# A change to a kernel

A Trainium2 kernel in Tile. Each change is traced through the code before it is run; then its result is given, and at the end why.

## The inputs

From the reference program:

~~~python
kernel_name = 'mk_macaron_d1_jaxref_r2_50e679'
~~~

The reference program's inputs, by name, type and shape:

~~~text
L0_attn_x: float32 [4, 4096, 512]
L0_attn_qkv_w: float32 [1536, 512]
L0_attn_qkv_b: float32 [1536]
L0_attn_rpb: float32 [16, 25]
L0_attn_proj_w: float32 [512, 512]
L0_attn_proj_b: float32 [512]
L0_ffn_weight: float32 [512, 512]
L0_ffn_bias: float32 [512]
~~~

## The kernel

This version passes the check below.

~~~python
from contextlib import ExitStack
import concourse.bass as bass
import concourse.tile as tile
from concourse import mybir
from concourse.masks import make_identity
from concourse._compat import with_exitstack
F32 = mybir.dt.float32
F16 = mybir.dt.float16
BF16 = mybir.dt.bfloat16
I32 = mybir.dt.int32
F8 = mybir.dt.float8e4
AF = mybir.ActivationFunctionType
ALU = mybir.AluOpType
AX = mybir.AxisListType
PSUM = bass.MemoryType.PSUM
DRAM = bass.MemoryType.DRAM
P = 128
HEADS = 16
NK = 13
NS = NK // 2
QN = 30
KN = QN + NK - 1
QR = 32
KV = 3 * KN
GROUP = 4
GT = GROUP * P
MAXB = 18
PSB = 6
RING = 8 * P
QB = 32
Q_MAX = 7.5
Q_EPS = 1e-30
LN_EPS = 1e-5
F8_SCALE = 64.0
BELOW_ONE = 1.0 - 2.0 ** -24
MASKED = -1e38
XS = 4.0
PS = 1024.0
QO, KO, VO, PO, FO = 0, 512, 1024, 1536, 2048
@with_exitstack
def macaron_kernel(
    ctx: ExitStack,
    tc: tile.TileContext,
    x: bass.AP,
    qkv_w: bass.AP,
    qkv_b: bass.AP,
    rpb: bass.AP,
    proj_w: bass.AP,
    proj_b: bass.AP,
    ffn_w: bass.AP,
    ffn_b: bass.AP,
    out: bass.AP,
):
    nc = tc.nc
    n_batch, length, dim = x.shape
    xf = x.rearrange("b l c -> (b l) c")
    of = out.rearrange("b l c -> (b l) c")
    KC = dim // P
    D = dim // HEADS
    NB = dim // QB
    NREL = 2 * NK - 1
    NT = n_batch * length // P
    NG = length // GT
    QSCALE = D ** -0.5
    assert D == QB == 32 and KC == 4 and rpb.shape == (HEADS, NREL) and length % GT == 0
    const = ctx.enter_context(tc.tile_pool(name="const", bufs=1))
    dram = ctx.enter_context(tc.tile_pool(name="dram", bufs=2, space=DRAM))
    ps_m = ctx.enter_context(tc.tile_pool(name="ps_m", bufs=3, space=PSUM))
    ps_s = ctx.enter_context(tc.tile_pool(name="ps_s", bufs=1, space=PSUM))
    ps_v = ctx.enter_context(tc.tile_pool(name="ps_v", bufs=1, space=PSUM))
    xp = ctx.enter_context(tc.tile_pool(name="xp", bufs=20))
    yp = ctx.enter_context(tc.tile_pool(name="yp", bufs=1))
    sm = ctx.enter_context(tc.tile_pool(name="sm", bufs=2))
    q8p = ctx.enter_context(tc.tile_pool(name="q8p", bufs=1))
    hlp = ctx.enter_context(tc.tile_pool(name="hlp", bufs=1))
    xtp = ctx.enter_context(tc.tile_pool(name="xtp", bufs=3))
    x2p = ctx.enter_context(tc.tile_pool(name="x2p", bufs=2))
    vtp = ctx.enter_context(tc.tile_pool(name="vtp", bufs=2))
    ident = const.tile([P, P], F32, name="ident")
    make_identity(nc, ident)
    nudge = const.tile([P, 1], F32, name="nudge")
    nc.gpsimd.memset(nudge, -(2.0 ** -28) * (1 + 2.0 ** -10))
    least = const.tile([P, 2 * NB], F32, name="least")
    nc.vector.memset(least, F8_SCALE * XS * Q_EPS)
    p_scale = const.tile([P, MAXB], F32, name="p_scale")
    nc.vector.memset(p_scale, PS)
    minus_half = const.tile([P, 2], F32, name="minus_half")
    nc.gpsimd.memset(minus_half, -0.5)
    wt = const.tile([P, 2, KC, 5 * dim], F16, name="wt")
    half_ffn_b = const.tile([P, dim], F32, name="half_ffn_b")
    after_b = const.tile([P, dim], F32, name="after_b")
    qk_b = const.tile([P, 2, KC], F32, name="qk_b")
    coef = const.tile([P, 4], F32, name="coef")
    cf, cp, alpha = coef[:, 0:1], coef[:, 1:2], coef[:, 2:3]
    table = const.tile([P, 3, KC, KN], F32, name="table")
    halo = const.tile([P, KC, 2, 2, KN], F16, name="halo")
    def bc(t, n):
        return t.unsqueeze(2).to_broadcast([t.shape[0], t.shape[1], n])
    def blocks(t):
        return t.rearrange("p (n q) -> p n q", q=QB)
    def tie_to_lower(t):
        nc.vector.scalar_tensor_tensor(t, t, BELOW_ONE, t, ALU.mult, ALU.min)
        ti = t.bitcast(I32)
        nc.vector.tensor_scalar(ti, ti, 1, None, ALU.bitwise_or)
    def product(pm, lhs, rhs):
        n = 0
        for a, b in ((0, 1), (1, 0), (0, 0)):
            for c in range(KC):
                nc.tensor.matmul(
                    pm, lhs(a, c), rhs(b, c), start=(n == 0), stop=(n == 3 * KC - 1)
                )
                n += 1
    slots = {}
    def begin(slot, stage, rank=5):
        slots.setdefault(slot, []).append((rank, stage))
    def run_slot(slot):
        for _, stage in sorted(slots.pop(slot, ()), key=lambda e: e[0]):
            for n, rank in stage:
                begin(slot + n, stage, rank)
                break
    xs, ys = {}, {}
    def load(t):
        xs[t] = xp.tile([P, dim], F32, tag="x", name=f"x{t}")
        nc.sync.dma_start(out=xs[t], in_=xf[t * P : (t + 1) * P, :])
    def statistics(t, which, mv):
        st = sm.tile([P, 6], F32, tag=f"st{which}", name=f"st{which}_{t}")
        nc.vector.bn_stats(st, xs[t])
        nc.vector.bn_aggr(mv, st)
    def factors(t, which, mv, n=1):
        rs = sm.tile([P, n], F32, tag=f"rs{which}{n}", name=f"rs{which}_{t}")
        nc.gpsimd.tensor_scalar(
            rs, mv[:, :n, 1], XS ** -2, LN_EPS * XS ** -2, ALU.mult, ALU.add
        )
        nc.gpsimd.tensor_tensor(rs, rs, minus_half[:, :n], ALU.pow)
        nb = sm.tile([P, n], F32, tag=f"nb{which}{n}", name=f"nb{which}_{t}")
        if n == 1:
            nc.gpsimd.tensor_scalar(nb, mv[:, 0, 0:1], rs, -1.0, ALU.mult, ALU.mult)
        else:
            nc.gpsimd.tensor_tensor(nb, mv[:, :n, 0], rs, ALU.mult)
            nc.gpsimd.tensor_scalar(nb, nb, -1.0, None, ALU.mult)
        return rs, nb
    def high(y, hl):
        nc.scalar.copy(hl[:, :, 0, :], y)
    def low(y, hl, dst):
        nc.vector.tensor_tensor(hl[:, :, 1, :], y, hl[:, :, 0, :], ALU.subtract)
        nc.sync.dma_start_transpose(out=dst, in_=hl.rearrange("p u s k -> p (u s k)"))
    together = {}
    def enlist(slot, t, which):
        together.setdefault(slot, ([], []))[0].append((t, which))
    def moments(slot, t, which):
        tiles, mv = together[slot]
        if not mv:
            mv.append(sm.tile([P, 2, 2], F32, tag="mv", name=f"mv{slot}"))
        statistics(t, which, mv[0][:, tiles.index((t, which)), :])
    def quantised_norms(slot):
        tiles, mv = together.pop(slot)
        n = len(tiles)
        rs, nb = factors(slot, "q", mv[0], n)
        yield 1, 1
        y = yp.tile([P, 2, dim], F32, tag="yq", bufs=2, name=f"yq{slot}")[:, :n]
        for u, (t, _) in enumerate(tiles):
            nc.scalar.activation(
                y[:, u], xs[t], AF.Identity, bias=nb[:, u : u + 1], scale=rs[:, u : u + 1]
            )
        yield 1, 1
        yb = y.rearrange("p u (n q) -> p (u n) q", q=QB)
        sc = sm.tile([P, 2 * NB], F32, tag="sc", name=f"sc{slot}")[:, : n * NB]
        nc.vector.tensor_reduce(sc, yb, AX.X, ALU.max, apply_absolute_value=True)
        nc.vector.scalar_tensor_tensor(
            sc, sc, F8_SCALE / Q_MAX, least[:, : n * NB], ALU.mult, ALU.max
        )
        r = sm.tile([P, 2 * NB], F32, tag="r", name=f"r{slot}")[:, : n * NB]
        nc.vector.reciprocal(r, sc)
        yield 1, 1
        nc.gpsimd.tensor_tensor(yb, yb, bc(r, QB), ALU.mult)
        yield 1, 1
        q8 = q8p.tile([P, 2, dim], F8, tag="q8", name=f"q8_{slot}")[:, :n]
        nc.scalar.activation(q8, y, AF.Identity, bias=nudge, saturate=False)
        yield 1, 3
        nc.gpsimd.tensor_tensor(
            yb, q8.rearrange("p u (n q) -> p (u n) q", q=QB), bc(sc, QB), ALU.mult
        )
        yield 1, 3
        hl = hlp.tile([P, 2, 2, dim], F16, tag="hlq", name=f"hlq{slot}")[:, :n]
        high(y, hl)
        yield 1, 1
        xT = xtp.tile([P, 2, 2, KC, P], F16, tag="xT", name=f"xT{slot}")
        low(y, hl, xT[:, :n].rearrange("p u s c q -> p (u s c) q"))
        for u, (t, _) in enumerate(tiles):
            ys[t] = xT[:, u]
    def ffn(t, which):
        xT = ys.pop(t)
        pm = ps_m.tile([P, dim], F32, tag="mm", name=f"pm{which}_{t}")
        product(
            pm, lambda s, c: xT[:, s, c, :], lambda s, c: wt[:, s, c, FO : FO + dim]
        )
        yield 1, 8
        nc.vector.scalar_tensor_tensor(xs[t], pm, cf, xs[t], ALU.mult, ALU.add)
    def first_half(t):
        yield from ffn(t, "f1")
        mv = sm.tile([P, 1, 2], F32, tag="mvn2", name=f"mvn2_{t}")
        statistics(t, "n2", mv[:, 0, :])
        yield 2, 2
        rs, nb = factors(t, "n2", mv)
        yield 1, 2
        y = yp.tile([P, 1, dim], F32, tag="yn2", bufs=1, name=f"yn2_{t}")
        nc.scalar.activation(y[:, 0], xs[t], AF.Identity, bias=nb, scale=rs)
        hl = hlp.tile([P, 1, 2, dim], F16, tag="hln2", name=f"hln2_{t}")
        high(y, hl)
        yield 1, 2
        g, i = divmod(t, GROUP)
        if i == 0:
            x2[g] = x2p.tile([P, 2, KC, GROUP, P], F16, tag="x2", name=f"x2_{g}")
        low(y, hl, x2[g][:, :, :, i, :].rearrange("p s c q -> p (s c) q"))
    x2 = {}
    v_dram = {}
    def values(t):
        g, i = divmod(t, GROUP)
        b, in_batch = divmod(t * P, length)
        if in_batch == 0:
            v_dram[b] = dram.tile([2, length, dim], F16, tag="vd", name=f"vd{b}")
        xg = x2[g]
        pm = ps_m.tile([P, dim], F32, tag="mm", name=f"pmv_{t}")
        product(pm, lambda s, c: xg[:, s, c, i, :], lambda s, c: wt[:, s, c, VO : VO + dim])
        yield 1, 7
        vt = vtp.tile([P, 2, dim], F16, tag="vt", name=f"vt{t}")
        nc.scalar.copy(vt[:, 0, :], pm)
        nc.vector.tensor_tensor(vt[:, 1, :], pm, vt[:, 0, :], ALU.subtract)
        nc.sync.dma_start(
            out=v_dram[b][:, in_batch : in_batch + P, :].rearrange("s l c -> l s c"), in_=vt
        )
    n_blocks = -(-length // QN)
    def span(j):
        q0 = min(j * QN, length - QN)
        return q0, min(max(q0 - NS, 0), length - KN)
    def kind(j):
        return 1 if j == 0 else 2 if j == n_blocks - 1 else 0
    def late(j):
        return QR - QN if j == n_blocks - 1 else 0
    group_blocks = []
    done = 0
    for g in range(NG):
        first = done
        while done < n_blocks and span(done)[1] + KN <= (g + 1) * GT:
            done += 1
        assert done - first <= MAXB
        group_blocks.append((first, done))
    assert done == n_blocks
    n_items = n_batch * NG * KC
    qk, probs, stacks = {}, {}, {}
    def item_of(m):
        g, c = divmod(m, KC)
        return g // NG, g % NG, c
    def project_qk(m):
        b, g, c = item_of(m)
        xg = x2[b * NG + g]
        t = qkp.tile([P, 2, 2, KN + GT], F16, tag="qk", name=f"qk{m}")
        qk[m] = t
        pms = []
        def project(s):
            pm = ps_m.tile([P, GT], F32, tag="mm", name=f"pmqk{s}_{m}")
            pms.append(pm)
            o = (QO, KO)[s] + c * P
            product(
                pm,
                lambda a, kc: wt[:, a, kc, o : o + P],
                lambda a, kc: xg[:, a, kc].rearrange("p i q -> p (i q)"),
            )
        def put_high(s):
            bias = qk_b[:, s, c : c + 1]
            nc.scalar.activation(t[:, s, 0, KN:], pms[s], AF.Identity, bias=bias)
        def put_low(s):
            bias = qk_b[:, s, c : c + 1]
            nc.vector.scalar_tensor_tensor(
                t[:, s, 1, KN:], pms[s], bias, t[:, s, 0, KN:], ALU.add, ALU.subtract
            )
        project(0)
        yield 1, 5
        project(1)
        put_high(0)
        if g > 0:
            nc.scalar.copy(t[:, :, :, :KN], halo[:, c])
        yield 1, 6
        put_low(0)
        put_high(1)
        if c == KC - 1:
            del x2[b * NG + g]
        yield 1, 0
        put_low(1)
        yield 2, 8
        if g + 1 < NG:
            nc.scalar.copy(halo[:, c], t[:, :, :, GT:])
    def load_stack(b, g, pair):
        j0, j1 = group_blocks[g]
        st = vsp.tile([P, MAXB, 2 * P], F16, tag="vs", name=f"vs{b}_{g}_{pair}")
        stacks[b, g, pair] = st
        vd = v_dram[b]
        runs = []
        for j in range(j0, j1):
            k0 = span(j)[1]
            if runs and k0 == runs[-1][1] + runs[-1][2] * QN:
                runs[-1][2] += 1
            else:
                runs.append([j - j0, k0, 1])
        for r, s in enumerate((0, 0, 1)):
            for i, k0, n in runs:
                nc.sync.dma_start(
                    out=st[r * KN : (r + 1) * KN, i : i + n, :],
                    in_=bass.AP(
                        vd.tensor, vd.offset + (s * length + k0) * dim + pair * 2 * P,
                        [[dim, KN], [QN * dim, n], [1, 2 * P]],
                    ),
                )
    def softmax(m):
        b, g, c = item_of(m)
        j0, j1 = group_blocks[g]
        n = j1 - j0
        t = qk.pop(m)
        ps = ps_s.tile([P, 3, 2, 256], F32, tag="s", name=f"ps{m}")
        for i in range(n):
            q0, k0 = (KN + at - g * GT for at in span(j0 + i))
            q0 -= late(j0 + i)
            u, w = divmod(i, PSB)
            for part, sides in ((0, 2), (1, 1)):
                for h in range(4):
                    rows = slice(h * D, (h + 1) * D)
                    nc.tensor.matmul(
                        ps[rows, u, :sides, w * KN : (w + 1) * KN],
                        t[rows, 0, part, q0 : q0 + QR], t[rows, 1, :sides, k0 : k0 + KN],
                        start=part == 0, stop=part == 1,
                    )
        def pieces(i, e):
            while i < e:
                u, w = divmod(i, PSB)
                whole = max((e - i) // PSB, 1) if w == 0 else 1
                f = min(e, (u + whole) * PSB)
                yield slice(u, u + whole), slice(w, w + (f - i) // whole)
                i = f
        yield 1, 9
        sf = sfp.tile([P, MAXB, KN], F32, tag="sf", name=f"sf{m}")
        s4 = sf.rearrange("p (u w) k -> p u w k", w=PSB)
        p4 = ps[:, :, :, : PSB * KN].rearrange("p u a (w k) -> p a u w k", k=KN)
        first = 1 if kind(j0) == 1 else 0
        last = n - (1 if kind(j1 - 1) == 2 else 0)
        for i, e in ((0, first), (first, last), (last, n)):
            for u, w in pieces(i, e):
                o = s4[:, u, w, :]
                bias = table[:, kind(j0 + i), c, :].unsqueeze(1).unsqueeze(1).to_broadcast(o.shape)
                nc.vector.tensor_tensor(o, p4[:, 0, u, w, :], bias, ALU.add)
        for u, w in pieces(0, n):
            o = s4[:, u, w, :]
            nc.vector.tensor_tensor(o, o, p4[:, 1, u, w, :], ALU.add)
        yield 5, 2
        s = sf[:, :n, :]
        top = sm.tile([P, MAXB], F32, tag="top", name=f"top{m}")
        nc.vector.tensor_reduce(top[:, :n], s, AX.X, ALU.max)
        yield 1, 4
        nc.gpsimd.tensor_tensor(s, s, bc(top[:, :n], KN), ALU.subtract)
        yield 1, 9
        nc.scalar.activation(s, s, AF.Exp, scale=alpha)
        yield 1, 4
        total = sm.tile([P, MAXB], F32, tag="total", name=f"total{m}")
        nc.vector.tensor_reduce(total[:, :n], s, AX.X, ALU.add)
        nc.vector.reciprocal(total[:, :n], total[:, :n])
        nc.vector.tensor_tensor(total[:, :n], total[:, :n], p_scale[:, :n], ALU.mult)
        yield 1, 4
        nc.gpsimd.tensor_tensor(s, s, bc(total[:, :n], KN), ALU.mult)
        yield 2, 8
        p = p_tile
        ph = p[:, :n, :KN]
        nc.scalar.copy(ph, s)
        nc.scalar.copy(p[:, :n, 2 * KN : KV], ph)
        yield 1, 4
        nc.gpsimd.tensor_tensor(p[:, :n, KN : 2 * KN], s, ph, ALU.subtract)
        pT = ptp.tile([P, MAXB, P], F16, tag="pT", name=f"pT{m}")
        nc.sync.dma_start_transpose(out=pT[:, :n, :], in_=p[:, :n, :].rearrange("p n k -> p (n k)"))
        probs[m] = pT
    def attend(m):
        b, g, c = item_of(m)
        j0, j1 = group_blocks[g]
        n = j1 - j0
        pT = probs.pop(m)
        st = stacks[b, g, c // 2]
        col = (c % 2) * P
        per = n if n * QN <= 512 else -(-n // 2)
        pv = ps_v.tile([P, 2, 512], F32, tag="v", name=f"pv{m}")
        for i in range(n):
            u, w = divmod(i, per)
            r = late(j0 + i)
            for h in range(4):
                nc.tensor.matmul(
                    pv[h * D : (h + 1) * D, u, w * QN : (w + 1) * QN],
                    st[:KV, i, col + h * D : col + (h + 1) * D],
                    pT[:KV, i, h * QR + r : h * QR + r + QN],
                    start=True, stop=True,
                )
        runs = []
        for i in range(n):
            u, w = divmod(i, per)
            q0 = b * length + (j0 + i) * QN
            skip = b * length + span(j0 + i)[0]
            skip = q0 - skip
            at, q, e = w * QN + skip, q0, QN - skip
            while e:
                k = min(e, (q // RING + 1) * RING - q)
                r = runs[-1] if runs else None
                if r and r[0] == u and r[1] + r[3] == at and q % RING:
                    r[3] += k
                else:
                    runs.append([u, at, q, k])
                at, q, e = at + k, q + k, e - k
        if c % 2 == 1:
            del stacks[b, g, c // 2]
        yield 1, 0
        for u, at, q, k in runs:
            r = q % RING
            nc.scalar.activation(
                ring[:, 0, c, r : r + k], pv[:, u, at : at + k], AF.Copy, scale=1.0 / PS
            )
        yield 1, 0
        for u, at, q, k in runs:
            r = q % RING
            nc.vector.scalar_tensor_tensor(
                ring[:, 1, c, r : r + k], pv[:, u, at : at + k], 1.0 / PS, ring[:, 0, c, r : r + k],
                ALU.mult, ALU.subtract,
            )
    def project_out(t, slot):
        r = t * P % RING
        pm = ps_m.tile([P, dim], F32, tag="mm", name=f"pmo_{t}")
        product(
            pm, lambda s, c: ring[:, s, c, r : r + P], lambda s, c: wt[:, s, c, PO : PO + dim]
        )
        yield 1, 8
        nc.vector.scalar_tensor_tensor(xs[t], pm, cp, xs[t], ALU.mult, ALU.add)
        moments(slot, t, "n3")
    def second_half(t):
        yield from ffn(t, "f2")
        nc.sync.dma_start(out=of[t * P : (t + 1) * P, :], in_=xs.pop(t))
    STEP = 7
    F1, V, QK, SC, PV, OUT, F2 = 6, 2 * STEP + 1, 5 * STEP + 3, 6 * STEP, 8 * STEP + 3, 13 * STEP + 2, 12
    def add_bias(t, b):
        nc.gpsimd.tensor_tensor(xs[t], xs[t], b, ALU.add)
    def one(f, *args):
        f(*args)
        return
        yield
    free = (n_items - 1) * STEP + PV + 3
    for t in range(NT):
        k = t * STEP
        begin(k - 18, one(load, t), 0)
        enlist(k - 10, t, "n1")
        begin(k - 11, one(moments, k - 10, t, "n1"), 1)
        begin(k + F1, first_half(t))
        begin(k + V, values(t))
        begin(k + F1 - 1, one(add_bias, t, half_ffn_b), 8)
        at = k + OUT
        if at > free:
            at = free + 4 * ((at - free) // STEP)
        begin(at - 5, one(add_bias, t, after_b), 8)
        enlist(at + 2, t, "n3")
        begin(at, project_out(t, at + 2))
        begin(at + F2 - 6, one(add_bias, t, half_ffn_b), 8)
        begin(at + F2, second_half(t))
    for slot in together:
        begin(slot, quantised_norms(slot), 1)
    for m in range(n_items):
        k = m * STEP
        begin(k + QK, project_qk(m))
        begin(k + SC, softmax(m), 6)
        begin(k + PV, attend(m), 6)
    for n in range(n_batch * NG):
        k = n * GROUP * STEP
        b, g = divmod(n, NG)
        begin(k + 6 * STEP, one(load_stack, b, g, 0), 9)
        begin(k + 8 * STEP, one(load_stack, b, g, 1), 9)
    with tc.tile_pool(name="setup", bufs=1) as sp, tc.tile_pool(name="scratch", bufs=2) as scr:
        fw = sp.tile([P, KC, dim], F32, name="fw")
        b12 = sp.tile([3 * KC, P], F32, name="b12")
        rp = sp.tile([HEADS, NREL + 2 * (QR - 1)], F32, name="rp")
        for o in range(KC):
            nc.sync.dma_start(out=fw[:, o, :], in_=ffn_w[o * P : (o + 1) * P, :])
        nc.scalar.dma_start(out=half_ffn_b, in_=ffn_b.partition_broadcast(P))
        nc.scalar.dma_start(out=after_b, in_=proj_b.partition_broadcast(P))
        nc.scalar.dma_start(out=b12, in_=qkv_b.rearrange("(c p) -> c p", p=P))
        nc.gpsimd.memset(rp, 0.0)
        nc.scalar.dma_start(out=rp[:, QR - 1 : QR - 1 + NREL], in_=rpb)
        rows = {}
        sq = sp.tile([P, 5 * KC], F32, name="sq")
        first = min(slots)
        for slot in range(first, first + 2 * STEP, STEP):
            run_slot(slot)
        chunks = (8, 9, 10, 11, 0, 4, 1, 5, 2, 6, 3, 7, 12, 13, 14, 15)
        for o in chunks:
            w, i = (qkv_w, o) if o < 3 * KC else (proj_w, o - 3 * KC)
            rows[o] = xp.tile([P, dim], F32, tag="x", name=f"rows{o}")
            nc.sync.dma_start(out=rows[o], in_=w[i * P : (i + 1) * P, :])
        for o in (*range(4 * KC, 5 * KC), *chunks):
            src = fw[:, o - 4 * KC, :] if o >= 4 * KC else rows[o]
            junk = scr.tile([P, dim], BF16, tag="junk", name=f"junk{o}")
            nc.scalar.activation(junk, src, AF.Square, accum_out=sq[:, o : o + 1])
        ptb = ps_m.tile([P, 512], F32, tag="mm", name="ptb")
        nc.tensor.transpose(ptb[:, : 3 * KC], b12, ident[: 3 * KC, : 3 * KC])
        bT = sp.tile([P, 3 * KC], F32, name="bT")
        nc.vector.tensor_copy(bT, ptb[:, : 3 * KC])
        b2 = sp.tile([P, 3 * KC], F32, name="b2")
        nc.vector.scalar_tensor_tensor(b2, bT, 2.0 ** -8, bT, ALU.mult, ALU.mult)
        nc.vector.tensor_tensor(sq[:, : 3 * KC], sq[:, : 3 * KC], b2, ALU.add)
        top5 = sp.tile([P, 5], F32, name="top5")
        up = sp.tile([P, 5], F32, name="up")
        down = sp.tile([P, 5], F32, name="down")
        def powers(lo, hi):
            w = hi - lo
            nc.vector.tensor_reduce(
                top5[:, lo:hi], sq[:, lo * KC : hi * KC].rearrange("p (m c) -> p m c", c=KC),
                AX.X, ALU.max,
            )
            ptn = ps_m.tile([P, 512], F32, tag="mm", name=f"ptn{lo}")
            nc.tensor.transpose(ptn[:w, :P], top5[:, lo:hi], ident)
            most = sp.tile([w, 1], F32, name=f"most{lo}")
            nc.vector.tensor_reduce(most, ptn[:w, :P], AX.X, ALU.max)
            diag = sp.tile([w, w], F32, name=f"diag{lo}")
            nc.vector.tensor_scalar(diag, ident[:w, :w], most, 2.0, ALU.mult, ALU.mult)
            ones_w = sp.tile([w, P], F32, name=f"ones{lo}")
            nc.gpsimd.memset(ones_w, 1.0)
            pb = ps_m.tile([P, 512], F32, tag="mm", name=f"pb{lo}")
            nc.tensor.matmul(pb[:, :w], ones_w, diag, start=True, stop=True)
            e = sp.tile([P, w], I32, name=f"e{lo}")
            nc.vector.tensor_copy(e.bitcast(F32), pb[:, :w])
            nc.vector.tensor_scalar(e, e, 23, None, ALU.logical_shift_right)
            nc.vector.tensor_scalar(e, e, 131, None, ALU.add)
            nc.vector.tensor_scalar(e, e, 1, None, ALU.logical_shift_right)
            nc.vector.tensor_scalar(e, e, 97, None, ALU.max)
            u, d = up[:, lo:hi].bitcast(I32), down[:, lo:hi].bitcast(I32)
            nc.vector.tensor_scalar(u, e, -1, 264, ALU.mult, ALU.add)
            nc.vector.tensor_scalar(u, u, 23, None, ALU.logical_shift_left)
            nc.vector.tensor_scalar(d, e, -10, None, ALU.add)
            nc.vector.tensor_scalar(d, d, 23, None, ALU.logical_shift_left)
        powers(4, 5)
        nc.vector.tensor_scalar(cf, down[:, 4:5], 0.5 / XS, None, ALU.mult)
        nc.gpsimd.tensor_scalar(half_ffn_b, half_ffn_b, 0.5, None, ALU.mult)
        def put_weights(o, hl):
            return nc.sync.dma_start_transpose(
                out=wt.rearrange("p s c o -> p (s c) o")[:, :, o * P : (o + 1) * P],
                in_=hl.rearrange("p s k -> p (s k)"),
            )
        def small(name):
            return sp.tile([P, KC * NB], F32, name=name)
        w_abs, w_sc, w_hi, w_lo, w_r = (
            small(s) for s in ("w_abs", "w_sc", "w_hi", "w_lo", "w_r")
        )
        def split_scale():
            nc.vector.tensor_scalar(
                w_hi.bitcast(I32), w_sc.bitcast(I32), -4096, None, ALU.bitwise_and
            )
            nc.vector.tensor_tensor(w_lo, w_sc, w_hi, ALU.subtract)
        for o in range(KC):
            nc.vector.tensor_reduce(
                w_abs[:, o * NB : (o + 1) * NB], blocks(fw[:, o, :]), AX.X, ALU.max,
                apply_absolute_value=True,
            )
        nc.vector.tensor_scalar(w_sc, w_abs, 1.0 / Q_MAX, None, ALU.mult)
        split_scale()
        nc.vector.scalar_tensor_tensor(w_abs, w_hi, -Q_MAX, w_abs, ALU.mult, ALU.add)
        nc.vector.scalar_tensor_tensor(w_abs, w_lo, -Q_MAX, w_abs, ALU.mult, ALU.add)
        nc.vector.scalar_tensor_tensor(w_sc, w_abs, 1.0 / Q_MAX, w_sc, ALU.mult, ALU.add)
        nc.vector.tensor_scalar(w_sc, w_sc, Q_EPS, None, ALU.max)
        nc.vector.reciprocal(w_r, w_sc)
        split_scale()
        w_back = small("w_back")
        nc.vector.tensor_scalar(w_back, w_sc, up[:, 4:5], F8_SCALE, ALU.mult, ALU.mult)
        def large(name, o, dt=F32):
            return scr.tile(
                [P, NB, QB], dt, tag=name, bufs=3 if name == "wu_" else KC, name=f"{name}{o}"
            )
        for o in range(KC):
            fwb = blocks(fw[:, o, :])
            def per(t):
                return bc(t[:, o * NB : (o + 1) * NB], QB)
            qh, q0 = large("wqh_", o, F16), large("wq0_", o)
            nc.vector.tensor_tensor(qh, fwb, per(w_r), ALU.mult)
            for i, b in enumerate((w_hi, w_lo)):
                u = large("wu_", f"{o}_{i}")
                nc.gpsimd.tensor_tensor(u, qh, per(b), ALU.mult)
                nc.vector.tensor_tensor(fwb, fwb, u, ALU.subtract)
            nc.vector.tensor_tensor(q0, fwb, per(w_r), ALU.mult)
            nc.vector.tensor_tensor(q0, q0, qh, ALU.add)
            q0f = q0.rearrange("p n q -> p (n q)")
            tie_to_lower(q0f)
            w8 = large("w8_", o, F8)
            nc.scalar.activation(
                w8.rearrange("p n q -> p (n q)"), q0f, AF.Copy, scale=1.0 / F8_SCALE,
                saturate=False,
            )
            nc.gpsimd.tensor_tensor(fwb, w8, per(w_back), ALU.mult)
            hl = scr.tile([P, 2, dim], F16, tag="whl", bufs=4, name=f"whlf{o}")
            nc.scalar.copy(hl[:, 0, :], fw[:, o, :])
            nc.vector.tensor_tensor(hl[:, 1, :], fw[:, o, :], hl[:, 0, :], ALU.subtract)
            put_weights(4 * KC + o, hl)
        ctx.enter_context(tc.manual_schedule())
        def put_scaled(o):
            s = up[:, o // KC : o // KC + 1]
            hl = scr.tile([P, 2, dim], F16, tag="whl", bufs=4, name=f"whl{o}")
            nc.scalar.activation(hl[:, 0, :], rows[o], AF.Copy, scale=s)
            yield 1, 9
            nc.vector.scalar_tensor_tensor(
                hl[:, 1, :], rows[o], s, hl[:, 0, :], ALU.mult, ALU.subtract
            )
            put_weights(o, hl)
        su, sd = up, down
        tab = sp.tile([P, 1], F32, name="tab")
        vb = sp.tile([P, KC], F32, name="vb")
        def scales():
            powers(0, 4)
            nc.vector.tensor_scalar(cp, sd[:, 2:3], sd[:, 3:4], 1.0 / XS, ALU.mult, ALU.mult)
            nc.vector.tensor_scalar(
                alpha, sd[:, 0:1], sd[:, 1:2], QSCALE * XS ** -2, ALU.mult, ALU.mult
            )
            nc.vector.tensor_scalar(
                tab, su[:, 0:1], su[:, 1:2], XS ** 2 / QSCALE, ALU.mult, ALU.mult
            )
            for s in (0, 1):
                nc.vector.tensor_scalar(
                    qk_b[:, s, :], bT[:, s * KC : (s + 1) * KC], su[:, s : s + 1], XS,
                    ALU.mult, ALU.mult,
                )
            nc.vector.tensor_scalar(
                vb, bT[:, 2 * KC :], su[:, 2:3], XS, ALU.mult, ALU.mult
            )
        def attention_bias():
            vbx = sp.tile([P, 2, KC, P], F16, name="vbx")
            nc.scalar.copy(vbx[:, 0], bc(vb, P))
            nc.vector.tensor_tensor(vbx[:, 1], bc(vb, P), vbx[:, 0], ALU.subtract)
            yield 1, 9
            pmb = ps_m.tile([P, dim], F32, tag="mm", name="pmb")
            product(pmb, lambda s, c: vbx[:, s, c, :], lambda s, c: wt[:, s, c, PO : PO + dim])
            yield 1, 9
            nc.vector.scalar_tensor_tensor(after_b, pmb, cp, after_b, ALU.mult, ALU.add)
        W = NREL + 2 * (QR - 1)
        rd = dram.tile([HEADS, QR, W], F32, tag="rd", name="rd")
        nc.sync.dma_start(out=rd, in_=rp.unsqueeze(1).to_broadcast([HEADS, QR, W]))
        shifted = sp.tile([P, KC, KN + NK - 1], F32, name="shifted")
        for h in range(4):
            nc.sync.dma_start(
                out=shifted[h * QR : (h + 1) * QR],
                in_=bass.AP(
                    rd.tensor, rd.offset + h * QR * W + QR - 1,
                    [[W - 1, QR], [4 * QR * W, KC], [1, KN + NK - 1]],
                ),
            )
        mask = sp.tile([QR, 3, KN], F32, name="mask")
        nc.gpsimd.memset(mask, 0.0)
        def keep(k, lo, hi, base, key, query):
            nc.gpsimd.affine_select(
                mask[:, k, lo:hi], mask[:, k, lo:hi], pattern=[[key, hi - lo]],
                compare_op=ALU.is_ge, fill=MASKED, base=base + key * lo, channel_multiplier=query,
            )
        keep(0, 0, KN, 0, 1, -1)
        keep(0, 0, KN, NK - 1, -1, 1)
        keep(1, 0, KN, NS, 1, -1)
        keep(1, NK, KN, NS, -1, 1)
        skip = QR - QN
        keep(2, 0, KN, NK - 1 + NS - skip, -1, 1)
        keep(2, 0, KN - NK, -NS + skip, 1, -1)
        masks = sp.tile([P, 3, KN], F32, name="masks")
        for h in range(4):
            nc.sync.dma_start(out=masks[h * QR : (h + 1) * QR], in_=mask)
        def put_table():
            for k, at in enumerate((NS, NK - 1, skip)):
                nc.vector.scalar_tensor_tensor(
                    table[:, k], shifted[:, :, at : at + KN], tab[:P],
                    masks[:, k : k + 1, :].to_broadcast([P, KC, KN]), ALU.mult, ALU.add,
                )
        begin(-11, one(scales), 9)
        for i, o in enumerate(chunks):
            begin(-9 + 2 * i, put_scaled(o), 9)
        begin(28, attention_bias(), 9)
        begin(26, one(put_table), 9)
        slot = first
        while slot < QK:
            run_slot(slot)
            slot += 1
    att = ctx.enter_context(tc.tile_pool(name="att", bufs=1))
    qkp = ctx.enter_context(tc.tile_pool(name="qkp", bufs=2))
    sfp = ctx.enter_context(tc.tile_pool(name="sfp", bufs=2))
    ptp = ctx.enter_context(tc.tile_pool(name="ptp", bufs=2))
    vsp = ctx.enter_context(tc.tile_pool(name="vsp", bufs=2))
    ring = att.tile([P, 2, KC, RING], F16, name="ring")
    p_tile = att.tile([P, MAXB, P], F16, name="p")
    nc.gpsimd.memset(p_tile, 0.0)
    while slots:
        run_slot(slot)
        slot += 1
_INS = [
    "L0_attn_x", "L0_attn_qkv_w", "L0_attn_qkv_b", "L0_attn_rpb", "L0_attn_proj_w",
    "L0_attn_proj_b", "L0_ffn_weight", "L0_ffn_bias",
]
def kernel(**inputs):
    import numpy as _np
    import concourse.bacc as _bacc
    from concourse.bass_utils import run_bass_kernel_spmd as _run
    nc = _bacc.Bacc("TRN2", target_bir_lowering=False, num_devices=1)
    arrays, args = {}, []
    for name in _INS:
        a = _np.ascontiguousarray(inputs[name])
        arrays[f"in_{name}_dram"] = a
        args.append(
            nc.dram_tensor(
                f"in_{name}_dram", a.shape, mybir.dt.from_np(a.dtype), kind="ExternalInput"
            ).ap()
        )
    shape = inputs["L0_attn_x"].shape
    args.append(nc.dram_tensor("out_dram", shape, F32, kind="ExternalOutput").ap())
    with tile.TileContext(nc, schedule_with_timeline_sim=True) as tc:
        macaron_kernel(tc, *args)
    r = _run(nc, [arrays], core_ids=[0])
    return r.results[0]["out_dram"]
~~~

## The check

Each version is built for the chip and then run in the instruction-level simulator with its race detector on. The run must end, and the outputs must be finite and agree with the reference within bounds. A version can fail by a data race, a semaphore race, a deadlock, NaN or inf, wrong values, a read of memory that it has not written, or a refusal by the build. The simulator fills memory that was never written with NaN and refuses most reads of bytes that still belong to an earlier tile. Tile gives a tile its slot at its first write; tiles of one tag take their slots in the order in which the code first writes them, while other ready work may be reordered; a deadlock over slots is found when the kernel is built.

## Change 1, to the kernel above

~~~diff
--- before.py
+++ after.py
@@ -150,26 +150,30 @@
     def moments(slot, t, which):
         tiles, mv = together[slot]
         if not mv:
-            mv.append(sm.tile([P, 2, 2], F32, tag="mv", name=f"mv{slot}"))
+            mv.append(sm.tile([P, 2, 2], F32, tag="mv", bufs=4, name=f"mv{slot}"))
         statistics(t, which, mv[0][:, tiles.index((t, which)), :])
     def quantised_norms(slot):
         tiles, mv = together.pop(slot)
         n = len(tiles)
         rs, nb = factors(slot, "q", mv[0], n)
         yield 1, 1
-        y = yp.tile([P, 2, dim], F32, tag="yq", bufs=2, name=f"yq{slot}")[:, :n]
+        spare = tiles[0][0] >= NT - GROUP
+        if spare:
+            y = xp.tile([P, dim], F32, tag="x", name=f"yq{slot}").unsqueeze(1)
+        else:
+            y = yp.tile([P, 2, dim], F32, tag="yq", bufs=2, name=f"yq{slot}")[:, :n]
         for u, (t, _) in enumerate(tiles):
             nc.scalar.activation(
                 y[:, u], xs[t], AF.Identity, bias=nb[:, u : u + 1], scale=rs[:, u : u + 1]
             )
         yield 1, 1
         yb = y.rearrange("p u (n q) -> p (u n) q", q=QB)
-        sc = sm.tile([P, 2 * NB], F32, tag="sc", name=f"sc{slot}")[:, : n * NB]
+        sc = sm.tile([P, 2 * NB], F32, tag="sc", bufs=4, name=f"sc{slot}")[:, : n * NB]
         nc.vector.tensor_reduce(sc, yb, AX.X, ALU.max, apply_absolute_value=True)
         nc.vector.scalar_tensor_tensor(
             sc, sc, F8_SCALE / Q_MAX, least[:, : n * NB], ALU.mult, ALU.max
         )
-        r = sm.tile([P, 2 * NB], F32, tag="r", name=f"r{slot}")[:, : n * NB]
+        r = sm.tile([P, 2 * NB], F32, tag="r", bufs=4, name=f"r{slot}")[:, : n * NB]
         nc.vector.reciprocal(r, sc)
         yield 1, 1
         nc.gpsimd.tensor_tensor(yb, yb, bc(r, QB), ALU.mult)
@@ -181,7 +185,11 @@
             yb, q8.rearrange("p u (n q) -> p (u n) q", q=QB), bc(sc, QB), ALU.mult
         )
         yield 1, 3
-        hl = hlp.tile([P, 2, 2, dim], F16, tag="hlq", name=f"hlq{slot}")[:, :n]
+        if spare:
+            hl = xp.tile([P, dim], F32, tag="x", name=f"hlq{slot}").bitcast(F16)
+            hl = hl.rearrange("p (u s k) -> p u s k", u=1, s=2)
+        else:
+            hl = hlp.tile([P, 2, 2, dim], F16, tag="hlq", name=f"hlq{slot}")[:, :n]
         high(y, hl)
         yield 1, 1
         xT = xtp.tile([P, 2, 2, KC, P], F16, tag="xT", name=f"xT{slot}")
@@ -198,16 +206,17 @@
         nc.vector.scalar_tensor_tensor(xs[t], pm, cf, xs[t], ALU.mult, ALU.add)
     def first_half(t):
         yield from ffn(t, "f1")
+        yield 1, 2
         mv = sm.tile([P, 1, 2], F32, tag="mvn2", name=f"mvn2_{t}")
         statistics(t, "n2", mv[:, 0, :])
-        yield 2, 2
+        yield 1, 2
         rs, nb = factors(t, "n2", mv)
         yield 1, 2
         y = yp.tile([P, 1, dim], F32, tag="yn2", bufs=1, name=f"yn2_{t}")
         nc.scalar.activation(y[:, 0], xs[t], AF.Identity, bias=nb, scale=rs)
         hl = hlp.tile([P, 1, 2, dim], F16, tag="hln2", name=f"hln2_{t}")
         high(y, hl)
-        yield 1, 2
+        yield 2, 2
         g, i = divmod(t, GROUP)
         if i == 0:
             x2[g] = x2p.tile([P, 2, KC, GROUP, P], F16, tag="x2", name=f"x2_{g}")
@@ -350,7 +359,7 @@
         for u, w in pieces(0, n):
             o = s4[:, u, w, :]
             nc.vector.tensor_tensor(o, o, p4[:, 1, u, w, :], ALU.add)
-        yield 5, 2
+        yield 1, 2
         s = sf[:, :n, :]
         top = sm.tile([P, MAXB], F32, tag="top", name=f"top{m}")
         nc.vector.tensor_reduce(top[:, :n], s, AX.X, ALU.max)
@@ -370,7 +379,7 @@
         ph = p[:, :n, :KN]
         nc.scalar.copy(ph, s)
         nc.scalar.copy(p[:, :n, 2 * KN : KV], ph)
-        yield 1, 4
+        yield 2, 4
         nc.gpsimd.tensor_tensor(p[:, :n, KN : 2 * KN], s, ph, ALU.subtract)
         pT = ptp.tile([P, MAXB, P], F16, tag="pT", name=f"pT{m}")
         nc.sync.dma_start_transpose(out=pT[:, :n, :], in_=p[:, :n, :].rearrange("p n k -> p (n k)"))
@@ -436,33 +445,49 @@
     def second_half(t):
         yield from ffn(t, "f2")
         nc.sync.dma_start(out=of[t * P : (t + 1) * P, :], in_=xs.pop(t))
+    EARLY = 2
     STEP = 7
-    F1, V, QK, SC, PV, OUT, F2 = 6, 2 * STEP + 1, 5 * STEP + 3, 6 * STEP, 8 * STEP + 3, 13 * STEP + 2, 12
-    def add_bias(t, b):
-        nc.gpsimd.tensor_tensor(xs[t], xs[t], b, ALU.add)
+    F1, V, QK, SC, PV, OUT, F2 = 5, 2 * STEP + 6, 5 * STEP + 3, 6 * STEP, 8 * STEP + 3, 13 * STEP + 2, 12
+    def add_bias(t, b, idle=True):
+        engine = nc.gpsimd if idle else nc.vector
+        engine.tensor_tensor(xs[t], xs[t], b, ALU.add)
     def one(f, *args):
         f(*args)
         return
         yield
-    free = (n_items - 1) * STEP + PV + 3
+    def out_slot(t):
+        g, i = divmod(t, GROUP)
+        ready = (g * GROUP + KC - 1) * STEP + PV + 3
+        if g == NT // GROUP - 1:
+            return ready + i
+        if g == NT // GROUP - 2:
+            return ready + 4 + 4 * i
+        return t * STEP + OUT
+    def second_slot(t):
+        left = NT - t
+        if left <= GROUP:
+            return out_slot(t) + 12
+        if left <= GROUP + 2:
+            return out_slot(NT - 1) + 3 + GROUP - left
+        return out_slot(t) + (F2 + 2 if left <= 2 * GROUP else F2)
     for t in range(NT):
         k = t * STEP
         begin(k - 18, one(load, t), 0)
         enlist(k - 10, t, "n1")
-        begin(k - 11, one(moments, k - 10, t, "n1"), 1)
+        if not 0 < t < EARLY:
+            begin(k - 11, one(moments, k - 10, t, "n1"), 1)
         begin(k + F1, first_half(t))
         begin(k + V, values(t))
-        begin(k + F1 - 1, one(add_bias, t, half_ffn_b), 8)
-        at = k + OUT
-        if at > free:
-            at = free + 4 * ((at - free) // STEP)
+        begin(k + F1, one(add_bias, t, half_ffn_b), 8)
+        at = out_slot(t)
         begin(at - 5, one(add_bias, t, after_b), 8)
         enlist(at + 2, t, "n3")
         begin(at, project_out(t, at + 2))
-        begin(at + F2 - 6, one(add_bias, t, half_ffn_b), 8)
-        begin(at + F2, second_half(t))
+        begin(at + 6, one(add_bias, t, half_ffn_b, NT - t > GROUP or t % 2), 8)
+        begin(second_slot(t), second_half(t))
     for slot in together:
-        begin(slot, quantised_norms(slot), 1)
+        if slot >= EARLY * STEP - 10:
+            begin(slot, quantised_norms(slot), 1)
     for m in range(n_items):
         k = m * STEP
         begin(k + QK, project_qk(m))
@@ -471,7 +496,7 @@
     for n in range(n_batch * NG):
         k = n * GROUP * STEP
         b, g = divmod(n, NG)
-        begin(k + 6 * STEP, one(load_stack, b, g, 0), 9)
+        begin(k + 6 * STEP + 4, one(load_stack, b, g, 0), 9)
         begin(k + 8 * STEP, one(load_stack, b, g, 1), 9)
     with tc.tile_pool(name="setup", bufs=1) as sp, tc.tile_pool(name="scratch", bufs=2) as scr:
         fw = sp.tile([P, KC, dim], F32, name="fw")
@@ -489,6 +514,11 @@
         first = min(slots)
         for slot in range(first, first + 2 * STEP, STEP):
             run_slot(slot)
+        for t in range(EARLY):
+            if t:
+                moments(t * STEP - 10, t, "n1")
+            for _ in quantised_norms(t * STEP - 10):
+                pass
         chunks = (8, 9, 10, 11, 0, 4, 1, 5, 2, 6, 3, 7, 12, 13, 14, 15)
         for o in chunks:
             w, i = (qkv_w, o) if o < 3 * KC else (proj_w, o - 3 * KC)
~~~

### Trace

1. Hunks in order.
 - `moments`, `quantised_norms`: tags `mv`, `sc`, `r` get bufs=4. A `spare` path takes `y` and `hl` from tag `x` (pool `xp`, 20 slots).
 - `first_half`: one more yield, and others redistributed.
 - `softmax`: yield 5 becomes 1, and a later 1 becomes 2.
 - Schedule: F1=5, V=20, new `out_slot` and `second_slot`, `add_bias` partly on Vector, `EARLY` = 2.
 - `load_stack` pair 0 moves by +4.
 - Setup runs two norms directly.

2. Are the small-tag sizes a space problem? `sc` and `r` are [P,32] F32, 128 bytes each, and `mv` is 16 bytes. Two more buffers of each add well under 1 KiB per partition. Growth is small.

3. Does the `spare` path have legal shapes? It needs n == 1. The n1 slot is 7t-10 and the n3 slot is normally 7t+95, so n1 of t shares with n3 of t-15. The n3 entry is enlisted first, so `tiles[0][0]` is t-15 and `spare` is false. For the last four, the n3 slots are 7NT+57..60; the group before uses 7NT+33, 37, 41, 45; tile NT-9 uses 7NT+32. None coincide, so n=1. `y` is [P,1,512], and `hl` is 512 F32 viewed as 1024 F16, split u=1, s=2, k=512. Both fit `high` and `low`.

4. Does the early path initialise everything? `first` = -18. Slots -18 and -11 run before the new loop: load(0), then load(1) and moments(0), which creates the `mv` of slot -10. The loop then calls moments(-3, 1) and drains both generators, leaving `ys[0]` and `ys[1]`. The skipped begins are the slots below 4, so tile 2 at slot 4 is still queued. Each norm runs once.

5. first_half timing: ffn at k+5, the update at +6, statistics at +7, factors at +8, high at +9, low at +11. `add_bias` at k+5 comes before the update. `values` at k+20 follows k+11. Tile 4g+3 is transposed at 28g+32, and the first `project_qk` of the group is at 28g+38. x2 of g+2 is first written at 28g+67, after the last read of x2[g] near 28g+60. Closed.

6. Values reach DRAM at (4g+3)*7+21 = 28g+42; pair 0 loads at 28g+46, pair 1 at 28g+56, and `attend` starts at 28g+59. Closed by these numbers.

7. Softmax: start s, scores to `sf` at s+1, max s+2, subtract s+3, exp s+4, total s+5, scale s+6, `p_tile` s+8, transpose s+10. The next item writes `p_tile` at s+15. `attend` is at s+17. Two `sf` buffers at s+1, s+8, s+15 outlast the use to s+10. Closed.

8. Last-group rotation: could slots deadlock? n3 norms start at 7NT+57..60, one slot apart. `q8` has one buffer: the next tile's write (rank 1) is emitted before the previous tile's Pool read (rank 3) in the same slot. The writer is on ScalarE, the reader on Pool, and that read needs only earlier ScalarE work. `xT` has three buffers: lows at 64, 65, 66, 67, while the first ffn read is at 67 with rank 5, after the rank 1 low. The DMA waits on PE, and that PE work needs only the first xT. No cycle is visible, though how manual scheduling treats this is not printed; some risk remains.

9. Is the ring complete when `project_out` reads it? The dependence is worked in general. A block goes to group g if `span(done)[1] + KN <= (g + 1) * GT`. For group 0 that is 30j-6+42 <= 512, so j <= 15, covering queries 0..479. If a batch has several groups, queries 480..511 belong to group 1's items, though they lie in tile 3 of group 0.

10. The old schedule with that: tile 4g+3 projects at (4g+3)*7+93 = 28g+114. The next group's last item stores its ring low half at (4g+7)*7+59+2 = 28g+110. The old order holds. The old tail clamp placed tile NT-5 at `free` = 7NT+55, after all items.

11. The new schedule: for g = NT/4-2, `ready` = (NT-5)*7+62 = 7NT+27, and `return ready + 4 + 4 * i` with i=3 gives 7NT+43. The last group's attends are m = NT-4..NT-1, with ring writes at 7NT+32/33, 39/40, 46/47 and 53/54. At slot 7NT+43 only c=0 and c=1 have been written for the straddling queries; c=2 and c=3 come afterwards. Tiles NT-8..NT-6 need only their own group's items and are fine.

12. Which lengths are possible? 512 gives 18 blocks in one group. 1024 gives 16, then 19, which breaks `assert done - first <= MAXB`. 2048 gives 16, 17, 18, 18 and passes. With 512 the straddle would not exist. But the halo copy, the `g > 0` branch, ring-wrap splitting inside an item and `per = n if n * QN <= 512` (true at n=16 or 17) serve only several groups per batch. OUT=93 likewise fits the 28g+110 limit, where 86 would do for a single group. Several groups per batch is much the likelier case.

13. What does the early read return? With length 2048 and 512 columns per group, the 1024-column ring has wrapped. The c=2 and c=3 columns of those 32 queries still hold attention output of tile NT-13. The ring is one tile and was written, so no NaN and no foreign tile. The later write is ordered after the read as a WAR dependency, so it is no race. `project_out` multiplies half-stale channels into `xs` for 32 rows, and FFN 2 carries that to the output.

14. Tail second halves: tile NT-5 is transposed at 7NT+52 and read at 7NT+60, tile NT-6 at 7NT+48 and 7NT+59. The half bias at at+6 follows the norm's read at at+3. GpSimd and Vector both work on SBUF here. Closed.

15. Weighing: the ring read of tile NT-5 is certain on every schedule if a batch has more than one group, and gives finite stale values. The slot inversion of step 8 is only possible. The forecast is wrong values.

Verdict before the run: it gives wrong values (chance of passing: 27 in 100).

### Result

The version deadlocked.

~~~text
DeadlockException: Deadlock detected!
Tile yq933_48197 (needed by I-48198, InstActivation from kernel.py::166) is waiting for a slot of tag 'yq' of pool 'yp' (bufs=2); all of that tag's slots are held by yq928_47973, yq929_47982.
If the tiles on a line above must be live at the same time, raise bufs= for their tag or give some of them another tag.
  line 743, in kernel: with tile.TileContext(nc, schedule_with_timeline_sim=True) as tc:
~~~

## Trying a fix

The message names one wait: the activation that first writes yq933, with yq928 and yq929 holding both yq slots. `7NT+33 = 929` gives NT=128, so these are the n3 norms of tiles 119, 120 and 121. The change's `return ready + 4 + 4 * i` brings the last two to 929 and 933; tile 119's stays at 928. A norm at s first writes y at s+1 and last reads it in `low` at s+7. Thus yq933 is written at 934, rank 1, before yq928's `high`, also on ScalarE, at 934, rank 3, and its `low` at 935: a cycle. Tiles 120 to 122 need later starts, which costs no SBUF. Step 11's early read stands in the same line: tile 123 projects at 939, ring writes end at 950. It moves to 951, its second half to 963.

~~~diff
--- before.py
+++ after.py
@@ -462,9 +462,9 @@
             return ready + i
         if g == NT // GROUP - 2:
-            return ready + 4 + 4 * i
+            return ready + (6 + 4 * i if i < GROUP - 1 else GROUP * STEP)
         return t * STEP + OUT
     def second_slot(t):
         left = NT - t
-        if left <= GROUP:
+        if left <= GROUP + 1:
             return out_slot(t) + 12
         if left <= GROUP + 2:
~~~

The norms now start at 928, 931, 935, 939 and 953; yq935 is written at 936, after yq928's last read at 935. Tile 123 shares slot 953 with tile 124, so n is 2, `spare` is false, and `xT` at 960 precedes both second halves at 963. The three `mm` slots suffice at 951/952 and 963/964. The close q8 and xT reuse of the last norms remains the main risk, though q8_929 evidently passed the same inversion. Chance of passing: 83 in 100.

The patched version passed the check.

The run confirms that wider spacing ends the slot wait; the patched version was not run on a chip. The patch cures the fault, at the price of later projections for tiles 120 to 123. "Step 11's early read stands in the same line" holds only if a batch has several groups, which the printed input shape [4, 4096, 512] settles. The move of tile 123 was not tested alone, so its need is unproven. A third `yq` buffer is another place to mend, at 4 KiB per partition; it was not tried, and nothing printed shows that the space is there.

## Why change 1 failed

A tag with `bufs=2` holds two live tiles, so norm n+2 may make its first write only once norm n's tile is released. A `yq` tile lives from S+1 to S+7. With 7 slots or more between norm n and norm n+2, the new tile's first write is emitted after the old tile's last read. The change left 5 at the seam, so the write stands on ScalarE ahead of the old tile's `high`, and neither can go first. At 6 slots only the `low` on VectorE would be emitted after the write, an inversion across engines like that of `q8`; neither version has that spacing. The starting kernel kept them at least 8 apart: steps of 7, then of 4 in its tail.

On a chip. The build stops while the instructions are being ordered, so no program exists and nothing reaches a chip.

The trace in hindsight. Step 8 went wrong. It asked "could slots deadlock?" for the last group and for `q8` and `xT` only. The last four norms take `y` from `xp`, so the tag `yq` was left to the group before, which no step checked.

Step 3 had already printed the deciding numbers, 7NT+32, 33 and 37, but used them only to show that none coincide. Setting them beside `bufs=2` and the S+1 to S+7 life of `y` gives three live tiles at 7NT+38.

Step 12 took several groups per batch as the likelier case, and steps 13 and 15 built the forecast on it. The build stopped before any value was computed, so the failing run neither shows nor excludes the stale read. The patched version projects tile NT-5 after the last ring write and would pass either way. One group per batch, length 512, gives 18 blocks, equal to `MAXB`, and has no straddle, but the printed input has length 4096. Branches such as `g > 0` were weak evidence.

Step 13 also miscounted: at length 2048 the third group's blocks cover queries up to 1529, so tile NT-5 would have 6 straddling queries, not the 32 of group 0.

To carry over. When a change moves stages closer in a manually ordered pipeline, list each tag's first-write and last-read slots across the seam between the old spacing and the new, ranks on the same engine included, and compare the number of live tiles with `bufs`. Where the count is larger, check whether the write that waits for a slot stands ahead of work that the slot's release needs.
